# A change to a kernel

A Trainium2 kernel in raw Bass. Each change is traced through the code before it is run; then its result is given, and at the end why.

## The inputs

The reference program's inputs, by name, type and shape:

~~~text
x: float32 [64, 128, 128]
adj: float32 [64, 128, 128]
nodemask: bool [64, 128]
L0_gnn_W1: float32 [128, 128]
L0_gnn_b1: float32 [128]
L0_gnn_W2: float32 [128, 128]
L0_gnn_b2: float32 [128]
L0_gnn_eps: float32 [1]
L1_gnn_W: float32 [128, 256]
L1_gnn_b: float32 [128]
L2_gnn_weight: float32 [128, 128]
L2_gnn_bias: float32 [128]
L3_gnn_W1: float32 [256, 128]
L3_gnn_b1: float32 [128]
L3_gnn_W2: float32 [128, 128]
L3_gnn_b2: float32 [128]
L3_gnn_gamma: float32 [128]
L3_gnn_beta: float32 [128]
~~~

## The kernel

This version passes the check below. Parts that the changes do not touch are left out, as marked.

~~~python
import concourse.bass as bass
from concourse import mybir
from contextlib import ExitStack
from functools import partial
P = 128
B = 64
GROUP = 2
GROUPS = B // GROUP
SLOTS = 4
ROUNDS = GROUPS // SLOTS
PERIOD = 24.2
APART = PERIOD / SLOTS
AGES1 = 4
UNITS = GROUPS
PERIOD3 = 16.6
GW = GROUP * P
ELL = 4
CSR = 2
SLOT_W = ELL * P
CSR_W = CSR * P
# ... lines 21 to 30 left out
def gnn_stack(nc, x_d, a_d, at_d, mask_d, diag_d, front_d, back_d, eps_d, a_g, at_g, out_d):
# ... lines 32 to 41 left out
    with ctx:
        def sb(name, shape, dt=f32):
            return ctx.enter_context(nc.sbuf_tensor(name, shape, dt))
        def sem(name):
            return ctx.enter_context(nc.semaphore(name))
# ... lines 47 to 68 left out
        ident3 = sb("ident3", [P, ELL - 1, P], f32r)
        odd = sb("odd", [P, ELL - 1, P], bf16)
        place = sb("place", [P, ELL])
        listed_i = sb("listed_i", [P, CSR], i32)
        listed = sb("listed", [P, CSR])
# ... lines 74 to 87 left out
        bias3 = sb("bias3", [P, ELL, P], bf16)
# ... lines 89 to 106 left out
        std = [[sb(f"std{l}_{k}", [P, GROUP]) for k in K4] for l in range(3)]
# ... lines 108 to 124 left out
        fits = sb("fits", [P, GROUPS, GROUP * (ELL + CSR)])
# ... lines 126 to 132 left out
        TE = [sb(f"TE{q}", [P, GROUP, ELL - 1, P], f32r) for q in K2]
# ... lines 134 to 136 left out
        S = [sb(f"S{q}", [P, GROUP, CSR_W], f32r) for q in K2]
        T = [sb(f"T{q}", [P, GROUP, CSR_W], f32r) for q in K2]
        ST = [sb(f"ST{q}", [P, GROUP * CSR, P]) for q in K2]
        hE = [sb(f"hE{g}", [P, SLOT_W]) for g in K2]
        hC = sb("hC", [P, GROUP * CSR_W])
        sqE = [sb(f"sqE{g}", [P, ELL, P]) for g in K2]
        sqC = sb("sqC", [P, GROUP * CSR, P])
        unlike = [sb(f"unlike{q}", [P, GROUP, P], bf16) for q in K2]
        ROWS3 = 2 * ELL + GROUP * CSR
        ssum = [sb(f"ssum{q}", [P, ROWS3]) for q in K2]
        esd = [sb(f"esd{q}", [P, ROWS3]) for q in K2]
        erstd = [sb(f"erstd{q}", [P, ROWS3]) for q in K2]
        wE = [sb(f"wE{q}", [P, ROWS3]) for q in K2]
        ym = [sb(f"ym{q}", [P, GROUP, ELL, P]) for q in K2]
        yC = [sb(f"yC{q}", [P, GROUP * CSR, P]) for q in K2]
        half = sb("half", [P, GROUP, 2, P])
        accE = [sb(f"accE{q}", [P, GROUP, P]) for q in K2]
        tot = [sb(f"tot{q}", [P, GROUP, P]) for q in K2]
# ... lines 155 to 161 left out
        y4 = [sb(f"y4{q}", [P, GROUP, P]) for q in K2]
# ... lines 163 to 165 left out
        bank = [ctx.enter_context(nc.psum_tensor(f"bank{n}", [P, 512], f32)) for n in range(8)]
# ... lines 167 to 191 left out
        YC_ps = spans(bank[5])
# ... lines 193 to 208 left out
        aWS, ayn, ahT = ym[0][:, 0, 0:TILES, :], yC[0][:, 0:TILES, :], hE[0][:, 0:CH]
        assum, aesd, aerstd = ssum[0][:, 0:TILES], esd[0][:, 0:TILES], erstd[0][:, 0:TILES]
        aosb, agout, atout, ay4 = accE[0][:, 0, :], tot[0][:, 0, :], tout[0][:, 0, :], y4[0][:, 0, :]
        aA, aAT, rest, nz = (hC[:, i * P:(i + 1) * P] for i in range(4))
        rank, pos32, acc, goff = sqC[:, 0, :], sqC[:, 1, :], sqC[:, 2, :], orstd[1][:, 0:1]
        s_eps = sem("epsilon_loaded")
        s_fill = sem("vector_fills_done")
        s_front = sem("first_constants_loaded")
        s_const = sem("const_loaded")
        s_mask = sem("mask_loaded")
        s_diag = sem("diag_loaded")
        s_setp = sem("pool_setup_done")
        s_diff = sem("diagonal_of_diff")
        s_ident = sem("identities_placed")
        s_v = sem("vector_setup_steps")
        s_scaled = sem("scaled_identity_ready")
        s_bias = sem("biases_split")
        s_tables = sem("edge_tables_ready")
        s_center = sem("layer2_centered")
        x_loaded = [sem(f"x_loaded{k}") for k in K4]
        a_loaded = [sem(f"a_loaded{k}") for k in K4]
        at_loaded = [sem(f"at_loaded{k}") for k in K4]
        names = ["a0_ready", "ai_done", "ad_ready", "sums_psum", "sums_ready", "hole_found", "found_ready", "rdeg_ready", "rsq_ready", "dis0_done", "dis_ready",
                 "ot_ready", "unlike_done", "hT_psum", "hT_ready", "u_psum", "rT_ready", "y_psum",
                 "t0_done", "stats0", "var0", "std0", "rstd0", "x1_ready",
                 "xT_psum", "xT_ready", "p_psum", "p_ready", "q_psum", "z_done",
                 "t1_done", "stats1", "var1", "std1", "rstd1", "x2_ready",
                 "gT_psum", "gT_ready", "o_psum", "xb_ready",
                 "t2_done", "stats2", "var2", "std2", "rstd2", "mean1", "shift1", "x3_ready",
                 "x3T_psum", "x3T_ready", "hh_psum", "hh_ready", "res_ready"]
        s = {n: sem(n) for n in names}
        stored = [sem(f"group_stored{k}") for k in K4]
        ot_stored = [sem(f"ot_stored{k}") for k in K4]
        cnt_ready = sem("cnt_ready")
        count_psum = sem("count_psum")
        most_done = sem("most_done")
        off_ready = sem("off_ready")
        most_ready = sem("most_ready")
        got_loaded = [sem(f"got_loaded{q}") for q in K2]
        gh_loaded = [sem(f"gh_loaded{q}") for q in K2]
        gres_loaded = [sem(f"gres_loaded{q}") for q in K2]
        names3 = ["QT_psum", "TE_ready", "Qp_ready", "begun_ready", "S_psum", "S_ready", "V_psum", "T_ready", "ST_psum", "ST_ready",
                  "split_up", "split_done", "hs_ready", "HE0_psum", "HE1_psum", "HC_psum", "hE0_ready", "hE1_ready", "hC_ready",
                  "YE0_psum", "YE1_psum", "YC_psum", "sqE0_ready", "sqE1_ready", "sqC_ready", "ssE0_ready", "ssE1_ready", "ssC_ready",
                  "esd_ready", "erstd_ready", "wE_ready", "ymE0_ready", "ymE1_ready", "yC_ready", "O_psum", "half_done", "accE_ready",
# ... lines 254 to 259 stand in the diff
                  "ssum_ready", "sd_ready", "rstd_done", "yn_ready", "O_psum", "acc_done", "O_ready", "gamma_done", "t_done", "stats_done",
                  "var_ready", "ostd_ready", "orstd_done", "out_ready"]
        a = {n: b[m] for n, m in zip(anames, names3)}
        a["stored"] = sem("graph_stored")
        def after(engine, name, n):
            engine.wait_ge(a[name], UNITS + n)
        SLOT_STORED = ROUNDS * 2 * 16 + 1
        def staggered(stages, r, counts, ages):
            times = [(at + APART * k, i, k) for i, (at, _) in enumerate(stages) for k in K4]
            for at, i, k in sorted((at % PERIOD, i, k) for at, i, k in times):
                age = int((stages[i][0] + APART * k) // PERIOD)
                assert age < AGES1
                if age in ages:
                    stages[i][1](k, r - age, counts[age][k])
        def count(r):
            return [SLOTS * r + k + 1 for k in K4]
        def is_last(r):
            return isinstance(r, int) and r == ROUNDS - 1
        def rounds(engine, stages, once=(), counted=()):
            def all_counts(r):
                return [count(r - age) for age in range(AGES1)]
            plan = [(at, 0, i, 0, stage) for i, (at, stage) in enumerate(once)]
            for i, (at, stage) in enumerate(stages):
                for k in K4:
# ... lines 284 to 293 left out
        def wait_past(engine, semaphore, n):
            if not isinstance(n, int) or n > 0:
                engine.wait_ge(semaphore, n)
        T3 = {"idx": 0, "T": 2.44, "spu": 3.82, "hs": 6.51, "beg": 7.08, "Qp": 7.27, "rows": 8.02, "spl": 8.21, "kS": 11.23, "V": 11.89,
              "g0": 12.34, "T2": 14.04, "r0": 14.78, "cols": 15.16, "gc": 15.34, "kST": 15.55, "g1": 15.81, "rc": 16.63, "r1": 17.9,
              "m0": 18.3, "mc": 19.24, "s0": 19.26, "m1": 19.31, "sqc": 20.27, "d0": 20.97, "s1": 21.21, "dc": 21.5, "d1": 23.51,
              "std": 23.58, "rec": 24.31, "w": 25.33, "x0": 25.58, "yn": 25.84, "x1": 25.92, "a1": 28.54, "a2": 29.78, "sc": 31.11,
              "tot": 33.56, "gm": 33.91, "rs": 34.76, "st": 35.78, "ag": 37.68, "fstd": 38.76, "frec": 41.49, "om": 43.47, "sh": 46.57,
              "app": 49.01}
        AGES = 4
        START3, EARLY, CATCH, COUNTED = 216.0, 5.0, 25.0, 217.0
        def at_end(u):
            return isinstance(u, int) and u == UNITS - 1
# ... lines 307 to 329 left out
        def units(engine, stages, counted=()):
            last = UNITS // 2 - 1
# ... lines 332 to 346 left out
        def _(sp):
# ... lines 348 to 380 left out
                sp.dma_start(run(gOT[q][:, :, :]), ot_s[bass.ds(u, 1), :, :].rearrange("o p c -> p (o c)")).then_inc(got_loaded[q], 16)
            def load_h(u, q):
                sp.dma_start(run(gH[q][:, :, :]), hh_s[bass.ds(u, 1), :, :].rearrange("o p c -> p (o c)")).then_inc(gh_loaded[q], 16)
            def load_res(u, q):
                sp.dma_start(run(gRES[q][:, :, :]), res_s[bass.ds(u, 1), :, :].rearrange("o p c -> p (o c)")).then_inc(gres_loaded[q], 16)
            def first_units():
                for q in K2:
                    sp.wait_ge(ot_stored[q], 17)
                    load_ot(q, q)
                for q in K2:
                    sp.wait_ge(stored[q], 33)
                    load_h(q, q)
                    load_res(q, q)
            def next_ot(q, u, count):
                if not isinstance(u, int) or u < UNITS - 2:
                    sp.wait_ge(b["QT_psum"], count())
                    load_ot(u + 2, q)
            def next_h(q, u, count):
                if not isinstance(u, int) or u < UNITS - 2:
                    sp.wait_ge(b["split_done"], count())
                    sp.wait_ge(b["hs_ready"], count())
                    load_h(u + 2, q)
            def next_res(q, u, count):
                if not isinstance(u, int) or u < UNITS - 2:
# ... lines 405 to 411 stand in the diff
            edge_stages = [(T3["idx"] + 0.5, next_ot), (max(T3["spl"], T3["hs"]) + 1.5, next_h), (T3["rs"] + 0.8, next_res), (T3["app"] + 1.0, store)]
            rounds(sp, dense_stages)
            passage(dense_stages, edge_stages, once=[(ROUNDS // 2 * PERIOD + PERIOD * 3, first_units)])
            units(sp, edge_stages)
            for k in K4:
                sp.wait_ge(stored[k], SLOT_STORED)
                sp.wait_ge(ot_stored[k], ROUNDS * 16 + 1)
            sp.wait_ge(most_ready, 1)
            fullest = sp.value_load(most_i[0:1, 0:1], min_val=0, max_val=P * P)
            with sp.If(fullest > CAPACITY):
                for q in K2:
                    sp.wait_ge(out_stored[q], UNITS // 2 * 16 + 1)
                def load_adj(g):
                    sp.dma_start(aA[:, :], a_g[bass.ds(g, 1), :, :].rearrange("o p c -> p (o c)")).then_inc(a["A_loaded"], 16)
                load_adj(0)
                with sp.Fori(1, B) as g:
                    after(sp, "counted", g)
                    load_adj(g)
                after(sp, "counted", B)
                def graph(p, h, g):
                    load_adj(g)
                    sp.dma_start(gH[0][:, h, :], hh_s[bass.ds(p, 1), :, h * 2 * P:(h + 1) * 2 * P].rearrange("o p c -> p (o c)")).then_inc(a["in_loaded"], 16)
                    sp.dma_start(aAT[:, :], at_g[bass.ds(g, 1), :, :].rearrange("o p c -> p (o c)")).then_inc(a["in_loaded"], 16)
                    sp.dma_start(gRES[0][:, h, :], res_s[bass.ds(p, 1), :, h * P:(h + 1) * P].rearrange("o p c -> p (o c)")).then_inc(a["res_loaded"], 16)
                    after(sp, "out_ready", g + 1)
                    sp.dma_start(out_d[bass.ds(g, 1), :, :].rearrange("o p c -> p (o c)"), ay4).then_inc(a["stored"], 16)
                every_graph(sp, graph)
                sp.wait_ge(a["stored"], 16 * B + 1)
            for q in K2:
                sp.wait_ge(out_stored[q], UNITS // 2 * 16 + 1)
        @block.gpsimd
        def _(pool):
# ... lines 444 to 453 left out
            nc.gpsimd.iota(listed_i[:, :], pattern=[[P, CSR]], base=0, channel_multiplier=1)
# ... lines 455 to 475 left out
            def scale_adj(k, r, n):
                pool.wait_ge(s["ai_done"], n)
                pool.wait_ge(s["dis_ready"], n)
                nc.gpsimd.tensor_tensor(AD[k][:, :, :], AD[k][:, :, :], spread_cols(dis[:, k, :]), ALU.mult).then_inc(s["ad_ready"], 1)
# ... lines 480 to 494 left out
            def negate_mean(k, r, n):
                pool.wait_ge(s["var1"], n)
                wait_past(pool, s["shift1"], n - SLOTS)
                nc.gpsimd.tensor_tensor(mean1[k][:, :], mv[1][k][:, :, 0], minus[:, :], ALU.mult).then_inc(s["mean1"], 1)
            def make_shift(k, r, n):
# ... lines 500 to 502 left out
                nc.gpsimd.tensor_tensor(shift1[k][:, :], mean1[k][:, :], rstd[1][k][:, :], ALU.mult).then_inc(s["shift1"], 1)
            def add_bias2(k, r, n):
                if isinstance(r, int) and r == 0:
# ... lines 506 to 525 left out
            def add_halves(q, u, count):
                if at_end(u):
# ... lines 528 to 531 left out
            def add_pairs(q, u, count):
                if at_end(u):
# ... lines 534 to 537 left out
            def times_gamma(q, u, count):
                if at_end(u):
                    return
                pool.wait_ge(b["tot_ready"], count())
                nc.gpsimd.tensor_tensor(tot[q][:, :, :], tot[q][:, :, :], spread_rows(C["gamma"]), ALU.mult).then_inc(b["gout_done"], 1)
            def add_residual(q, u, count):
                if at_end(u):
# ... lines 545 to 547 left out
                wait_past(pool, b["out_ready"], count(2))
                nc.gpsimd.tensor_tensor(tout[q][:, :, :], tot[q][:, :, :], gRES[q][:, :, :], ALU.add).then_inc(b["tout_ready"], 1)
            def weights(q, u, count):
                if at_end(u):
                    return
                if isinstance(u, int) and u == 0:
# ... lines 554 to 557 left out
                wait_past(pool, b["yC_ready"], count(2))
                nc.gpsimd.tensor_tensor(wE[q][:, :], erstd[q][:, :], fits[:, bass.ds(u, 1), :].rearrange("p o d -> p (o d)"), ALU.mult).then_inc(b["wE_ready"], 1)
            def out_mean(q, u, count):
                pool.wait_ge(b["omv_ready"], count())
                wait_past(pool, b["oshift_ready"], count(2))
                nc.gpsimd.tensor_tensor(omean[q][:, :], omv[q][:, :, 0], minus[:, :], ALU.mult).then_inc(b["omean_ready"], 1)
            def out_shift(q, u, count):
                pool.wait_ge(b["omean_ready"], count())
                pool.wait_ge(b["orstd_done"], count())
                wait_past(pool, b["out_ready"], count(2))
                nc.gpsimd.tensor_tensor(oshift[q][:, :], omean[q][:, :], orstd[q][:, :], ALU.mult).then_inc(b["oshift_ready"], 1)
            dense_stages = [(3.9, add_scaled), (20.34, add_identity), (20.37, mark_edges), (26.78, find_holes), (28.51, keep_counts), (33.57, negate_mean),
                     (34.21, make_shift), (34.26, guard_root), (35.9, scale_adj), (37.09, add_bias2), (48.2, residual)]
            edge_stages = [(T3["spl"], split_lower), (T3["hs"], add_ends), (T3["a1"], add_halves), (T3["a2"], add_pairs), (T3["gm"], times_gamma),
                      (T3["rs"], add_residual), (T3["w"], weights), (T3["om"], out_mean), (T3["sh"], out_shift)]
# ... lines 573 to 577 left out
            with pool.If(fullest > CAPACITY):
                def graph(p, h, g):
# ... lines 580 to 591 left out
                    nc.gpsimd.tensor_tensor(agout, aosb, C["gamma"], ALU.mult).then_inc(a["gamma_done"], 1)
# ... lines 593 to 597 left out
        def _(act):
# ... lines 599 to 612 left out
            def ln_std(layer):
                def stage(k, r, n):
                    act.wait_ge(s[f"var{layer}"], n)
                    nc.scalar.activation(std[layer][k][:, :], mv[layer][k][:, :, 1], ACT.Sqrt, bias=eps_col[:, 0:1]).then_inc(s[f"std{layer}"], 1)
                return stage
            def evict(src, dst, wait, done, func=ACT.Copy, **kw):
# ... lines 619 to 626 left out
            def keep_sums(k, r, n):
# ... lines 628 to 631 left out
                nc.scalar.activation(sums[:, k, :, :], sums_ps, ACT.Copy).then_inc(s["sums_ready"], 1)
            def apply1(k, r, n):
                act.wait_ge(s["shift1"], n)
                for g in range(GROUP):
                    last = nc.scalar.activation(xn[1][k][:, g, :], t[1][k][:, g, :], ACT.Identity, bias=shift1[k][:, g:g + 1],
                                                scale=rstd[1][k][:, g:g + 1])
                last.then_inc(s["x2_ready"], 1)
            def apply2(k, r, n):
                act.wait_ge(s["rstd2"], n)
                for g in range(GROUP):
                    last = nc.scalar.activation(xn[2][k][:, g, :], t[2][k][:, g, :], ACT.Copy, scale=rstd[2][k][:, g:g + 1])
                last.then_inc(s["x3_ready"], 1)
            def keep_hh(k, r, n):
                act.wait_ge(stored[k], 32 * r + 1)
                act.wait_ge(s["hh_psum"], n)
                nc.scalar.activation(hh[k][:, :, :], hh_ps, ACT.Copy).then_inc(s["hh_ready"], 1)
# ... lines 648 to 650 left out
            def identities():
                nc.scalar.activation(ident3[:, :, :], ident[:, :].unsqueeze(1).to_broadcast([P, ELL - 1, P]), ACT.Copy).then_inc(s_ident, 1)
# ... lines 653 to 658 left out
            def split_upper(q, u, count):
# ... lines 660 to 662 left out
                nc.scalar.activation(gHu[q][:, :, :], gH[q][:, :, :], ACT.Copy).then_inc(b["split_up"], 1)
            def keep_Q(q, u, count):
                if isinstance(u, int) and u == 0:
# ... lines 666 to 671 left out
            def keep_S(q, u, count):
                act.wait_ge(b["S_psum"], count())
                wait_past(act, b["HC_psum"], count(2))
                nc.scalar.activation(S[q][:, :, :], SV_ps, ACT.Copy).then_inc(b["S_ready"], 1)
            def keep_ST(q, u, count):
                act.wait_ge(b["ST_psum"], count())
                wait_past(act, b["O_psum"], count(2))
                nc.scalar.activation(ST[q][:, :, :], ST_ps, ACT.Copy).then_inc(b["ST_ready"], 1)
            def hidden_ell(g):
                def stage(q, u, count):
                    act.wait_ge(b[f"HE{g}_psum"], count())
                    wait_past(act, b[f"YE{g}_psum"], count(1))
                    nc.scalar.activation(hE[g][:, :], HE_ps, ACT.Relu, bias=C["L3_b1"]).then_inc(b[f"hE{g}_ready"], 1)
                return stage
            def hidden_csr(q, u, count):
                act.wait_ge(b["HC_psum"], count())
                wait_past(act, b["YC_psum"], count(1))
                nc.scalar.activation(hC[:, :], run(HC_ps), ACT.Relu, bias=C["L3_b1"]).then_inc(b["hC_ready"], 1)
            def square_ell(g):
                def stage(q, u, count):
                    act.wait_ge(b[f"YE{g}_psum"], count())
                    wait_past(act, b[f"ssE{g}_ready"], count(1))
                    nc.scalar.activation(sqE[g][:, :, :], YE_ps[g], ACT.Square).then_inc(b[f"sqE{g}_ready"], 1)
                return stage
            def square_csr(q, u, count):
                act.wait_ge(b["YC_psum"], count())
                wait_past(act, b["ssC_ready"], count(1))
                nc.scalar.activation(sqC[:, :, :], YC_ps, ACT.Square).then_inc(b["sqC_ready"], 1)
            def spread(q, u, count):
                act.wait_ge(b["ssE0_ready"], count())
                act.wait_ge(b["ssE1_ready"], count())
# ... lines 703 to 727 stand in the diff
            act.wait_ge(most_ready, 1)
            fullest = act.value_load(most_i[0:1, 0:1], min_val=0, max_val=P * P)
            with act.If(fullest > CAPACITY):
                def graph(p, h, g):
                    with act.Fori(0, ALL_CHUNKS) as c:
                        n = g * ALL_CHUNKS + c + 1
                        after(act, "S_psum", n)
                        nc.scalar.activation(aS, aS_ps, ACT.Copy).then_inc(a["S_ready"], 1)
                        after(act, "ST_psum", n)
                        nc.scalar.activation(aST, aST_ps, ACT.Copy).then_inc(a["ST_ready"], 1)
                        after(act, "H_psum", n)
                        nc.scalar.activation(ahT, aH_ps, ACT.Relu, bias=C["L3_b1"]).then_inc(a["hT_ready"], 1)
                        after(act, "Y_psum", n)
                        nc.scalar.activation(asq, aY_ps, ACT.Square).then_inc(a["sq_ready"], 1)
                        after(act, "ssum_ready", n)
                        nc.scalar.activation(aesd, assum, ACT.Sqrt, bias=eps_col[:, 0:1], scale=invp).then_inc(a["sd_ready"], 1)
                        after(act, "rstd_done", n)
                        for i in range(TILES):
                            last = nc.scalar.activation(ayn[:, i, :], aY_ps[:, i, :], ACT.Copy, scale=aerstd[:, i:i + 1])
                        last.then_inc(a["yn_ready"], 1)
                    after(act, "var_ready", g + 1)
                    nc.scalar.activation(ostd[0][:, 0:1], omv[0][:, 0, 1:2], ACT.Sqrt, bias=eps_col[:, 0:1]).then_inc(a["ostd_ready"], 1)
                every_graph(act, graph)
        @block.vector
        def _(dve):
# ... lines 753 to 763 left out
            for i in range(ELL - 1):
                nc.vector.memset(odd[:, i, :], 2.0 * i + 1.0)
            for i in range(ELL):
                nc.vector.memset(place[:, i:i + 1], float(i))
            for i, counter in enumerate(stored + ot_stored + out_stored + [a["stored"]]):
# ... lines 769 to 774 left out
            nc.vector.tensor_scalar(scaled_id[:, :], ident[:, :], w2mean[:, 0:1], None, ALU.mult).then_inc(s_scaled, 1)
# ... lines 776 to 786 left out
            def edge_tables():
# ... lines 788 to 790 left out
                nc.vector.tensor_scalar(edge7[:, :], edge[:, 0:CSR_W], 2.0, 2.0 * ELL - 1.0, ALU.mult, ALU.add)
                nc.vector.scalar_tensor_tensor(tq[:, :], tri[:, :], 2.0, ident[:, :], ALU.mult, ALU.add).then_inc(s_tables, 1)
# ... lines 793 to 795 left out
            def center(row, matrix, row_out, matrix_out):
                nc.vector.tensor_reduce(b2mean[:, :], row, AX.X, ALU.add)
                then(nc.vector.tensor_reduce(w2mean[:, :], matrix, AX.X, ALU.add))
                nc.vector.tensor_scalar(b2mean[:, :], b2mean[:, :], invp, None, ALU.mult)
                then(nc.vector.tensor_scalar(w2mean[:, :], w2mean[:, :], invp, None, ALU.mult))
# ... lines 801 to 807 left out
            def split_layer3():
                split_bias(b2c[:, :], bias3, ELL, 4)
# ... lines 810 to 818 left out
            def layer_norm(layer):
# ... lines 820 to 830 left out
                def ln_rstd(k, r, n):
                    dve.wait_ge(s[f"std{layer}"], n)
                    nc.vector.reciprocal(rstd[layer][k][:, :], std[layer][k][:, :]).then_inc(s[f"rstd{layer}"], 1)
                def ln_apply(k, r, n):
                    dve.wait_ge(s[f"rstd{layer}"], n)
                    for g in range(GROUP):
                        last = nc.vector.tensor_scalar(xn[layer][k][:, g, :], t[layer][k][:, g, :], mv[layer][k][:, g, 0:1],
                                                       rstd[layer][k][:, g:g + 1], ALU.subtract, ALU.mult)
# ... lines 839 to 845 left out
            def sum0(k, r, n):
                dve.wait_ge(x_loaded[k], 16 * r + 16)
                dve.wait_ge(s["y_psum"], n)
                for g in range(GROUP):
                    last = nc.vector.scalar_tensor_tensor(t[0][k][:, g, :], y_ps[:, g, :], mask[:, bass.ds(GROUP * (SLOTS * r + k) + g, 1)],
                                                          X[k][:, g, :], ALU.mult, ALU.add)
# ... lines 852 to 859 left out
            def sum1a(k, r, n):
# ... lines 861 to 863 left out
                for g in range(GROUP):
                    last = nc.vector.scalar_tensor_tensor(z[k][:, g, :], q_ps[:, g, :], rdeg[:, k, g:g + 1],
                                                          own[k][:, g, :], ALU.mult, ALU.add)
# ... lines 867 to 870 left out
            def sum2(k, r, n):
# ... lines 872 to 874 left out
                for g in range(GROUP):
                    last = nc.vector.scalar_tensor_tensor(t[2][k][:, g, :], o_ps[:, g, :], dis[:, k, g:g + 1],
                                                          xb[k][:, g, :], ALU.mult, ALU.add)
# ... lines 878 to 881 left out
            def cast_counts():
# ... lines 883 to 885 left out
                nc.vector.tensor_scalar(cnt[:, :].rearrange("p (u g) -> p u g", g=GROUP), found[:, :, :], float(ELL), 0.0,
                                        ALU.subtract, ALU.max).then_inc(cnt_ready, 1)
                nc.vector.tensor_tensor(fits[:, :, 0:GROUP * ELL].rearrange("p u (g d) -> p u g d", g=GROUP),
                                        place[:, :].unsqueeze(1).unsqueeze(1).to_broadcast([P, GROUPS, GROUP, ELL]),
                                        found[:, :, :].unsqueeze(3).to_broadcast([P, GROUPS, GROUP, ELL]), ALU.is_lt)
            def fullest_graph():
                dve.wait_ge(count_psum, 1)
                nc.vector.tensor_copy(off[:, :], off_ps)
                nc.vector.tensor_scalar(off2[:, :], off_ps, 2.0, None, ALU.mult).then_inc(off_ready, 1)
                nc.vector.tensor_tensor(fits[:, :, GROUP * ELL:ROWS3].rearrange("p u (g c) -> p u g c", g=GROUP),
                                        listed[:, :].unsqueeze(1).unsqueeze(1).to_broadcast([P, GROUPS, GROUP, CSR]),
                                        graph_ps.rearrange("p (u g) -> p u g", g=GROUP).unsqueeze(3).to_broadcast([P, GROUPS, GROUP, CSR]), ALU.is_lt)
# ... lines 898 to 900 left out
                nc.vector.scalar_tensor_tensor(most[0:1, 0:1], most[0:1, 1:2], float(P * P), most[0:1, 0:1], ALU.mult, ALU.add).then_inc(most_done, 1)
                dve.wait_ge(most_done, 2)
                nc.vector.tensor_scalar(most_i[0:1, :], most[0:1, 0:1], float(P * P), 0.0, ALU.min, ALU.max).then_inc(most_ready, 1)
            def spread_last(ap, width=P):
                return ap.unsqueeze(2).to_broadcast([P, ap.shape[1], width])
            def begin(q, u, count):
                if isinstance(u, int) and u == 0:
                    dve.wait_ge(off_ready, 1)
                wait_past(dve, b["ST_psum"], count(2))
                for g in K2:
                    last = nc.vector.tensor_scalar(begun[q][:, g, :], edge[:, 0:CSR_W], off[:, bass.ds(u * GROUP + g, 1)], None, ALU.is_ge)
                last.then_inc(b["begun_ready"], 1)
            def slot_edges(q, u, count):
                dve.wait_ge(b["QT_psum"], count())
                wait_past(dve, b["HE1_psum"], count(2))
                nc.vector.tensor_tensor(TE[q][:, :, :, :], QT_ps.unsqueeze(2).to_broadcast([P, GROUP, ELL - 1, P]),
                                        odd[:, :, :].unsqueeze(1).to_broadcast([P, GROUP, ELL - 1, P]), ALU.is_equal).then_inc(b["TE_ready"], 1)
            def list_edges(q, u, count):
                dve.wait_ge(b["V_psum"], count())
                wait_past(dve, b["HC_psum"], count(2))
                nc.vector.tensor_tensor(T[q][:, :, :], SV_ps, edge7[:, :].unsqueeze(1).to_broadcast([P, GROUP, CSR_W]),
                                        ALU.is_equal).then_inc(b["T_ready"], 1)
            def sums_ell(g):
                def stage(q, u, count):
                    dve.wait_ge(b[f"sqE{g}_ready"], count())
                    wait_past(dve, b["esd_ready"], count(2))
                    nc.vector.tensor_reduce(ssum[q][:, g * ELL:(g + 1) * ELL], sqE[g][:, :, :], AX.X, ALU.add).then_inc(b[f"ssE{g}_ready"], 1)
                return stage
            def sums_csr(q, u, count):
                dve.wait_ge(b["sqC_ready"], count())
# ... lines 931 to 936 stand in the diff
                if at_end(u):
                    dve.wait_ge(b["erstd_ready"], count())
                    wait_past(dve, b["yC_ready"], count(2))
                    dve.wait_ge(b["wE_ready"], count(1))
                    nc.vector.tensor_tensor(wE[q][:, :], erstd[q][:, :], fits[:, u, :], ALU.mult).then_inc(b["wE_ready"], 1)
            def weigh_ell(g):
                def stage(q, u, count):
                    dve.wait_ge(b["wE_ready"], count())
                    wait_past(dve, b["half_done"], count(2))
                    nc.vector.tensor_tensor(ym[q][:, g, :, :], YE_ps[g], spread_last(wE[q][:, g * ELL:(g + 1) * ELL]), ALU.mult).then_inc(b[f"ymE{g}_ready"], 1)
                    if at_end(u) and g == 1:
                        last_ends(q, u, count)
                        total(q, u, count)
# ... lines 950 to 955 stand in the diff
            def last_ends(q, u, count):
                dve.wait_ge(b["ymE0_ready"], count())
                dve.wait_ge(b["ymE1_ready"], count())
                dve.wait_ge(b["accE_ready"], count(1))
                nc.vector.tensor_tensor(half[:, :, :, :], ym[q][:, :, 0:2, :], ym[q][:, :, 2:4, :], ALU.add).then_inc(b["half_done"], 1)
                dve.wait_ge(b["half_done"], count())
                nc.vector.tensor_tensor(accE[q][:, :, :], half[:, :, 0, :], half[:, :, 1, :], ALU.add).then_inc(b["accE_ready"], 1)
            def last_sums(q, u, count):
                dve.wait_ge(b["tot_ready"], count())
                dve.wait_ge(b["tout_ready"], count(1))
                nc.vector.tensor_tensor(tot[q][:, :, :], tot[q][:, :, :], C["gamma"].unsqueeze(1).to_broadcast([P, GROUP, P]), ALU.mult).then_inc(b["gout_done"], 1)
                dve.wait_ge(b["gout_done"], count())
                dve.wait_ge(gres_loaded[q], (u - q) * 8 + 16)
                nc.vector.tensor_tensor(gRES[q][:, :, :], tot[q][:, :, :], gRES[q][:, :, :], ALU.add).then_inc(b["tout_ready"], 1)
            def total(q, u, count):
                dve.wait_ge(b["O_psum"], count())
                dve.wait_ge(b["accE_ready"], count())
                wait_past(dve, b["tout_ready"], count(2))
                nc.vector.tensor_tensor(tot[q][:, :, :], O_ps, accE[q][:, :, :], ALU.add).then_inc(b["tot_ready"], 1)
            def out_stats(q, u, count):
                dve.wait_ge(b["tout_ready"], count())
                for g in K2:
                    last = nc.vector.bn_stats(ostats[q][:, g, :], (gRES if at_end(u) else tout)[q][:, g, :])
                last.then_inc(b["ostats_done"], 1)
            def out_var(q, u, count):
                dve.wait_ge(s_const, 16)
                dve.wait_ge(b["ostats_done"], count())
                wait_past(dve, b["ostd_ready"], count(2))
                wait_past(dve, b["omean_ready"], count(2))
                for g in K2:
                    last = nc.vector.bn_aggr(omv[q][:, g, :], ostats[q][:, g, :])
                last.then_inc(b["omv_ready"], 1)
            def out_rstd(q, u, count):
                dve.wait_ge(b["ostd_ready"], count())
                wait_past(dve, b["out_ready"], count(2))
# ... lines 991 to 1003 stand in the diff
            def middle_var(q, u, count):
                if not at_end(u):
                    out_var(q, u, count)
                if isinstance(u, int) and u == UNITS - 2:
                    out_stats(q + 1, u + 1, lambda d=0: count(d - 1))
                    out_var(q + 1, u + 1, lambda d=0: count(d - 1))
            dense_stages = [(5.48, find_flaws), (14.94, sum0), (15.62, stats0), (16.57, var0), (19.4, rstd0), (20.43, apply0), (26.49, degrees), (27.21, sum1a),
                     (28.48, sum1b), (30.57, stats1), (31.6, inverse_root), (31.93, var1), (32.89, rstd1), (39.51, sum2),
# ... lines 1012 to 1018 stand in the diff
            dve.wait_ge(most_ready, 1)
            fullest = dve.value_load(most_i[0:1, 0:1], min_val=0, max_val=P * P)
            with dve.If(fullest > CAPACITY):
                dve.wait_ge(b["oshift_ready"], UNITS)
                nc.vector.tensor_scalar(edge1[:, :], edge[:, :], 1.0, None, ALU.add)
                def mark(n):
                    after(dve, "A_loaded", 16 * n)
                    nc.vector.tensor_scalar(nz[:, :], aA[:, :], 0.0, None, ALU.not_equal).then_inc(a["nz_done"], 1)
                    after(dve, "nz_done", n)
                with dve.Fori(0, B) as g:
                    mark(g + 1)
                    nc.vector.tensor_reduce(cntf[:, bass.ds(g, 1)], nz[:, :], AX.X, ALU.add).then_inc(a["counted"], 1)
                after(dve, "counted", B)
                nc.vector.tensor_copy(cnt[:, :], cntf[:, :]).then_inc(a["cnt_ready"], 1)
                after(dve, "off_psum", 1)
                nc.vector.tensor_copy(off[:, :], aoff_ps).then_inc(a["off_ready"], 1)
                after(dve, "off_ready", 1)
                def graph(p, h, g):
                    mark(g + (B + 1))
                    nc.vector.tensor_copy(goff[:, :], off[:, bass.ds(g, 1)])
                    nc.vector.memset(acc[:, :], 0.0)
                    nc.vector.tensor_tensor_scan(rank[:, :], nz[:, :], zeros[:, :], 0.0, ALU.add, ALU.add).then_inc(a["rank_done"], 1)
                    after(dve, "rank_done", g + 1)
                    nc.vector.scalar_tensor_tensor(pos32[:, :], rank[:, :], goff[:, 0:1], nz[:, :], ALU.add, ALU.mult).then_inc(a["shifted"], 1)
                    with dve.Fori(0, ALL_CHUNKS) as c:
# ... lines 1044 to 1053 left out
                        nc.vector.tensor_tensor(aWS, aM_ps, aST, ALU.mult).then_inc(a["WS_ready"], 1)
# ... lines 1055 to 1061 left out
                        after(dve, "O_psum", n)
# ... lines 1063 to 1074 left out
                    nc.vector.tensor_scalar(ay4, atout, omv[0][:, 0, 0:1], orstd[0][:, 0:1], ALU.subtract, ALU.mult).then_inc(a["out_ready"], 1)
                every_graph(dve, graph)
        @block.tensor
        def _(pe):
# ... lines 1079 to 1093 left out
            def mlp0a(k, r, n):
                if isinstance(r, int) and r == 0:
# ... lines 1096 to 1104 left out
            def mlp0b(k, r, n):
                if isinstance(r, int) and r == 0:
# ... lines 1107 to 1117 left out
            def project1(k, r, n):
                if isinstance(r, int) and r == 0:
# ... lines 1120 to 1131 left out
            def project2(k, r, n):
                if isinstance(r, int) and r == 0:
# ... lines 1134 to 1152 left out
            def indices(q, u, count):
                if isinstance(u, int) and u == 0:
# ... lines 1155 to 1162 left out
            def start_rows(q, u, count):
                if isinstance(u, int) and u == 0:
# ... lines 1165 to 1174 left out
            def start_columns(q, u, count):
                pe.wait_ge(b["T_ready"], count())
                for i in range(GROUP * CSR):
                    g, c = i // CSR, i % CSR
                    last = nc.tensor.matmul(ST_ps[:, i, :], begun[q][:, g, c * P:(c + 1) * P], diff[:, :], start=True, stop=True)
                last.then_inc(b["ST_psum"], 1)
            def gather_ell(g):
                def stage(q, u, count):
                    pe.wait_ge(b["split_done"], count())
                    pe.wait_ge(b["TE_ready"], count())
                    if isinstance(u, int) and u == 0:
# ... lines 1186 to 1198 left out
            def gather_csr(q, u, count):
                pe.wait_ge(b["split_done"], count())
                pe.wait_ge(b["T_ready"], count())
                if isinstance(u, int) and u == 0:
# ... lines 1203 to 1209 left out
                last.then_inc(b["HC_psum"], 1)
            def project(ps, hidden, tiles, done):
                nc.tensor.matmul(run(ps), ones_b[:, :], run(bias3[:, :, :]), start=True, stop=False)
                for i in range(tiles):
                    last = nc.tensor.matmul(ps[:, i, :], hidden[:, i * P:(i + 1) * P], w2c[:, :], start=False, stop=i == tiles - 1)
                last.then_inc(b[done], 1)
            def mlp_ell(g):
                def stage(q, u, count):
                    if isinstance(u, int) and u == 0:
                        pe.wait_ge(s["z_done"] if g == 0 else s["sums_ready"], GROUPS)
                        pe.wait_ge(s_bias, 3)
                        pe.wait_ge(most_done, 1)
                    pe.wait_ge(b[f"hE{g}_ready"], count())
                    wait_past(pe, b[f"ymE{g}_ready"], count(1))
                    project(YE_ps[g], hE[g], ELL, f"YE{g}_psum")
                return stage
            def mlp_csr(q, u, count):
                if isinstance(u, int) and u == 0:
                    pe.wait_ge(s["t2_done"], GROUPS)
                pe.wait_ge(b["hC_ready"], count())
                wait_past(pe, b["yC_ready"], count(1))
                project(YC_ps, hC, GROUP * CSR, "YC_psum")
            def scatter(q, u, count):
                if isinstance(u, int) and u == 0:
                    pe.wait_ge(s["hh_ready"], GROUPS)
                pe.wait_ge(b["yC_ready"], count())
                pe.wait_ge(b["ST_ready"], count())
                wait_past(pe, b["tot_ready"], count(1))
                for g in K2:
                    for c in range(CSR):
                        last = nc.tensor.matmul(O_ps[:, g, :], ST[q][:, g * CSR + c, :], yC[q][:, g * CSR + c, :], start=c == 0, stop=c == CSR - 1)
                last.then_inc(b["O_psum"], 1)
            dense_stages = [(5.87, hidden0), (7.19, mlp0a), (12.19, mlp0b), (21.57, count_row), (22.18, turn1), (24.73, project1), (36.61, aggregate2),
                     (38.48, project2), (49.49, turn3), (54.26, project3)]
            edge_stages = [(T3["idx"], indices), (T3["rows"], start_rows), (T3["V"], place_rows), (T3["cols"], start_columns), (T3["g0"], gather_ell(0)),
                      (T3["g1"], gather_ell(1)), (T3["gc"], gather_csr), (T3["m0"], mlp_ell(0)), (T3["m1"], mlp_ell(1)), (T3["mc"], mlp_csr),
                      (T3["sc"], scatter)]
            rounds(pe, dense_stages)
            pe.wait_ge(s_ident, 1)
            passage(dense_stages, edge_stages, once=[(COUNTED + 0.8, count_graphs)])
            units(pe, edge_stages)
            pe.wait_ge(most_ready, 1)
            fullest = pe.value_load(most_i[0:1, 0:1], min_val=0, max_val=P * P)
            with pe.If(fullest > CAPACITY):
                after(pe, "cnt_ready", 1)
                nc.tensor.matmul(aoff_ps, tri[:, :], cnt[:, :], start=True, stop=True).then_inc(a["off_psum"], 1)
                def graph(p, h, g):
                    with pe.Fori(0, ALL_CHUNKS) as c:
                        n = g * ALL_CHUNKS + c + 1
                        after(pe, "begun_ready", n)
                        nc.tensor.matmul(aS_ps, diff[:, :], abegun, start=True, stop=True).then_inc(a["S_psum"], 1)
                        for i in range(TILES):
# ... lines 1262 to 1288 left out
                        last.then_inc(a["O_psum"], 1)
# ... lines 1290 to 1323 left out
~~~

## The check

Each version is built for the chip and then run in the instruction-level simulator with its race detector on. The run must end, and the outputs must be finite and agree with the reference within bounds. A version can fail by a data race, a semaphore race, a deadlock, NaN or inf, wrong values, a read of memory that it has not written, or a refusal by the build. The simulator fills memory that was never written with NaN and refuses most reads of bytes that still belong to an earlier tile.

## Change 1, to the kernel above

~~~diff
--- before.py
+++ after.py
@@ -254,6 +254,7 @@
                   "tot_ready", "gout_done", "tout_ready", "ostats_done", "omv_ready", "omean_ready", "ostd_ready", "orstd_done", "oshift_ready", "out_ready"]
         b = {n: sem("u_" + n) for n in names3}
         out_stored = [sem(f"out_stored{q}") for q in K2]
+        last_ready = sem("last_ready")
         anames = ["A_loaded", "nz_done", "counted", "cnt_ready", "off_psum", "off_ready", "in_loaded", "res_loaded", "split_up", "split_done",
                   "at_high", "at_rest", "at_middle", "at_split", "rank_done", "shifted", "pos_ready", "begun_ready", "S_psum", "S_ready",
                   "ST_psum", "ST_ready", "V_psum", "T_ready", "T16_ready", "H_psum", "hT_ready", "M_psum", "WS_ready", "Y_psum", "sq_ready",
@@ -405,7 +406,12 @@
                     sp.wait_ge(b["tout_ready"], count())
                     load_res(u + 2, q)
             def store(q, u, count):
-                sp.wait_ge(b["out_ready"], count())
+                if isinstance(u, int) and u == UNITS - 2:
+                    return
+                if at_end(u):
+                    sp.wait_ge(last_ready, 1)
+                else:
+                    sp.wait_ge(b["out_ready"], count())
                 sp.dma_start(out_d[bass.ds(u * GROUP, GROUP), :, :].rearrange("g p f -> p g f"), (gRES if at_end(u) else y4)[q][:, :, :]).then_inc(out_stored[q], 16)
             dense_stages = [(24.2, next_a), (25.28, next_x), (25.66, next_at), (26.27, keep(ot, ot_s, "ot_ready", ot_stored)),
                      (58.51, keep(res, res_s, "res_ready", stored)), (69.62, keep(hh, hh_s, "hh_ready", stored))]
@@ -703,25 +709,40 @@
                 act.wait_ge(b["ssC_ready"], count())
                 wait_past(act, b["erstd_ready"], count(2))
                 nc.scalar.activation(esd[q][:, :], ssum[q][:, :], ACT.Sqrt, bias=eps_col[:, 0:1], scale=invp).then_inc(b["esd_ready"], 1)
+                if at_end(u):
+                    act.wait_ge(b["wE_ready"], count())
+                    wait_past(act, b["O_psum"], count(2))
+                    act.wait_ge(b["yC_ready"], count(1))
+                    for i in range(GROUP * CSR):
+                        last = nc.scalar.activation(yC[q][:, i, :], YC_ps[:, i, :], ACT.Copy, scale=wE[q][:, 2 * ELL + i:2 * ELL + i + 1])
+                    last.then_inc(b["yC_ready"], 1)
             def out_std(q, u, count):
+                if isinstance(u, int) and u == UNITS - 2:
+                    apply_out(1 - q, u - 1, lambda d=0: count(d + 1))
                 act.wait_ge(b["omv_ready"], count())
                 wait_past(act, b["orstd_done"], count(2))
                 nc.scalar.activation(ostd[q][:, :], omv[q][:, :, 1], ACT.Sqrt, bias=eps_col[:, 0:1]).then_inc(b["ostd_ready"], 1)
+            def middle_apply(q, u, count):
+                if not (isinstance(u, int) and u in (UNITS - 3, UNITS - 1)):
+                    apply_out(q, u, count)
             def apply_out(q, u, count):
-                if at_end(u):
-                    return
                 act.wait_ge(b["oshift_ready"], count())
                 act.wait_ge(out_stored[q], (u - q) * 8 + 1)
                 for g in K2:
                     last = nc.scalar.activation(y4[q][:, g, :], tout[q][:, g, :], ACT.Identity, bias=oshift[q][:, g:g + 1],
                                                 scale=orstd[q][:, g:g + 1])
+                    if isinstance(u, int) and u == UNITS - 2 and g == 0:
+                        last.then_inc(b["out_ready"], 1)
                 last.then_inc(b["out_ready"], 1)
+                if isinstance(u, int) and u == UNITS - 2:
+                    act.wait_ge(b["out_ready"], UNITS)
+                    act.dma_start(out_d[u * GROUP:(u + 1) * GROUP, :, :].rearrange("g p f -> p g f"), y4[q][:, :, :]).then_inc(out_stored[q], 16)
             dense_stages = [(6.13, keep_hT), (9.59, relu_u), (18.14, ln_std(0)), (22.88, keep_xT), (25.51, keep_sums), (26.81, keep_p), (29.16, root_rowsum),
                      (32.43, ln_std(1)), (34.71, apply1), (37.63, keep_gT), (44.5, ln_std(2)), (46.32, apply2), (51.26, keep_x3T),
                      (54.46, keep_hh)]
             edge_stages = [(T3["spu"], split_upper), (T3["Qp"], keep_Q), (T3["kS"], keep_S), (T3["kST"], keep_ST), (T3["r0"], hidden_ell(0)),
                       (T3["r1"], hidden_ell(1)), (T3["rc"], hidden_csr), (T3["s0"], square_ell(0)), (T3["s1"], square_ell(1)),
-                      (T3["sqc"], square_csr), (T3["std"], spread), (T3["fstd"], out_std), (T3["app"], apply_out)]
+                      (T3["sqc"], square_csr), (T3["std"], spread), (T3["fstd"], out_std), (T3["app"], middle_apply)]
             rounds(act, dense_stages, once=[(PERIOD, identities)])
             passage(dense_stages, edge_stages)
             units(act, edge_stages)
@@ -931,6 +952,9 @@
                 wait_past(dve, b["esd_ready"], count(2))
                 nc.vector.tensor_reduce(ssum[q][:, 2 * ELL:ROWS3], sqC[:, :, :], AX.X, ALU.add).then_inc(b["ssC_ready"], 1)
             def invert(q, u, count):
+                if at_end(u):
+                    out_rstd(q, u - 2, lambda d=0: count(d + 2))
+                    total(1 - q, u - 1, lambda d=0: count(d + 1))
                 dve.wait_ge(b["esd_ready"], count())
                 wait_past(dve, b["wE_ready"], count(2))
                 nc.vector.reciprocal(erstd[q][:, :], esd[q][:, :]).then_inc(b["erstd_ready"], 1)
@@ -950,6 +974,8 @@
                         last_sums(q, u, count)
                 return stage
             def weigh_csr(q, u, count):
+                if at_end(u):
+                    return
                 dve.wait_ge(b["wE_ready"], count())
                 wait_past(dve, b["O_psum"], count(2))
                 nc.vector.tensor_tensor(yC[q][:, :, :], YC_ps, spread_last(wE[q][:, 2 * ELL:ROWS3]), ALU.mult).then_inc(b["yC_ready"], 1)
@@ -991,13 +1017,15 @@
                 nc.vector.reciprocal(orstd[q][:, :], ostd[q][:, :]).then_inc(b["orstd_done"], 1)
                 if at_end(u):
                     dve.wait_ge(b["orstd_done"], count())
-                    dve.wait_ge(b["out_ready"], count(1))
                     for g in K2:
                         last = nc.vector.tensor_scalar(gRES[q][:, g, :], gRES[q][:, g, :], omv[q][:, g, 0:1], orstd[q][:, g:g + 1], ALU.subtract, ALU.mult)
-                    last.then_inc(b["out_ready"], 1)
+                    last.then_inc(last_ready, 1)
             def middle_total(q, u, count):
-                if not at_end(u):
+                if not (isinstance(u, int) and u >= UNITS - 2):
                     total(q, u, count)
+            def middle_rstd(q, u, count):
+                if not (isinstance(u, int) and u == UNITS - 3):
+                    out_rstd(q, u, count)
             def middle_stats(q, u, count):
                 if not at_end(u):
                     out_stats(q, u, count)
@@ -1012,7 +1040,7 @@
                      (41.27, stats2), (42.85, var2), (44.78, rstd2)]
             edge_stages = [(T3["beg"], begin), (T3["T"], slot_edges), (T3["T2"], list_edges), (T3["d0"], sums_ell(0)), (T3["d1"], sums_ell(1)), (T3["dc"], sums_csr),
                       (T3["rec"], invert), (T3["x0"], weigh_ell(0)), (T3["x1"], weigh_ell(1)), (T3["yn"], weigh_csr),
-                      (T3["tot"], middle_total), (T3["st"], middle_stats), (T3["ag"], middle_var), (T3["frec"], out_rstd)]
+                      (T3["tot"], middle_total), (T3["st"], middle_stats), (T3["ag"], middle_var), (T3["frec"], middle_rstd)]
             rounds(dve, dense_stages, once=[(21, split_layer1), (22, center_layer2), (26, center_layer3), (26.1, diagonal_flaws), (72, split_layer3)], counted=(1, 2, 3))
             passage(dense_stages, edge_stages, once=[(COUNTED, cast_counts), (COUNTED + 1.2, fullest_graph)])
             units(dve, edge_stages, counted=range(-8, 1))
~~~

### Trace

1. Hunks, in order.
 - A new semaphore `last_ready`.
 - SP `store`: returns at u=30, waits `last_ready` at u=31, else `out_ready`; source `gRES[1]` at the end.
 - ACT `spread`: at u=31 it also writes `yC[1]` from `YC_ps` (bank 5), scaled by `wE[1]`.
 - ACT `out_std`: at u=30 it first runs `apply_out(1, 29)`. `middle_apply` skips 29 and 31. `apply_out(30)` increments `out_ready` twice and starts a DMA from the ACT queue on `out_stored[0]`.
 - DVE `invert(31)`: runs `out_rstd(1, 29)` and `total(0, 30)` first.
 - DVE `weigh_csr(31)` is dropped.
 - DVE `out_rstd(31)`: loses its `out_ready` wait and increments `last_ready`.
 - `middle_total` skips 30 and 31; `middle_rstd` skips 29; stage lists are renamed.

2. Counts. UNITS = 32 and `count(d)` is u+1-d, as the existing `lambda d=0: count(d - 1)` for unit 31 called from unit 30 implies. In `invert(31)`, `count(d + 2)` is 30-d and `count(d + 1)` is 31-d, right for units 29 and 30. In `out_std(30)`, `count(d + 1)` is 30-d, right for 29. The q arguments are 1, 0 and 1, matching the parity.

3. Are 29 and 30 Python ints where the new tests run? The body of `units` is left out. With PERIOD3 = 16.6 and q=1 shifted by half a period (8.3, as the T3 table suggests), `app` of unit 29 is at 57.31 (age 3, trip 17), `frec` of 29 at 49.79 (age 2, trip 16), `out_std(30)` at 38.76 (trip 17). The pair loop ends before trip 15, so these fall in the peeled end, like the existing `u == UNITS - 2` test in `middle_var`. No duplicate or missing unit shows.

4. `out_ready` total. Units 0..29 give 30. Unit 30 gives 31 at g=0 and 32 at g=1; unit 31 gives none. The map `a = {n: b[m]...}` with `UNITS + n` needs each shared semaphore at 32 at the end; `zip` stops before `out_ready`, which is at 32 too. Can a wait be met by the half-done 31? Waits that remain: `add_residual(30)` for 29, `out_shift(31)` for 30, `out_rstd(31)` for 30, `store(29)` for 30. None asks for 31, and `act.wait_ge(b["out_ready"], UNITS)` needs both increments. Each of the two activations carries one `then_inc`. Closed.

5. The ACT store. `act.wait_ge(out_stored[q], (u - q) * 8 + 1)` is 241 for u=30: the initial 1 plus 15 stores of 16 for units 0..28, so the SP increments on that semaphore are complete before the ACT one. The DMA reads `y4[0]` after the wait for 32, so both halves are written; being on the same engine alone would not suffice, and the wait is there. The end is 1 + 16·16 = 257, the `UNITS // 2 * 16 + 1` SP waits for. Rows 60..61 are those of `u * GROUP`. A plain DMA from ACT is a legal HWDGE issuer according to the Trainium skill (DMA: Bandwidth & Descriptors).

6. `store(31)`. `last_ready` starts at zero, one increment on the g=1 `tensor_scalar`, one wait for 1. DVE is strict FIFO in the Trainium skill (TensorE page, engine queue depths), so the last instruction's increment covers g=0, the pattern used throughout. `out_stored[1]` receives unit 31's 16. The dropped `out_ready` wait ordered two engines' increments of one semaphore; DVE no longer increments it. The data it touches, `gRES[1]`, `omv[1]`, `orstd[1]`, is not touched by unit 30's apply. `orstd[1]` is rewritten after `wait_past(dve, b["out_ready"], count(2))` = 30, after apply 29 read it.

7. Unit 31's `yC`. ACT waits `wE_ready` 32 (DVE's write at the end of `invert`), `O_psum` 30 (scatter of unit 29 is done with `yC[1]`), `yC_ready` 31 (DVE's last increment). Thus the ACT increment to 32 follows all the DVE ones, and `scatter(31)` waits 32. `YC_ps` for unit 31 was awaited by `square_csr(31)` at phase 11.97 of trip 16, ahead of `spread(31)` at 15.28. Who else touches bank 5 then? `mlp_csr(31)` is complete, and DVE's `weigh_csr(31)` returns, so no two engines share the bank. The scale `wE[q][:, 8+i:9+i]` is a [P,1] fp32 SBUF operand, the form `apply2` uses with Copy; columns 8..11 lie within ROWS3 = 12.

8. Does ACT blocking in `spread(31)` close a cycle? ACT waits for `wE` 32, which DVE produces after `out_rstd(29)`, `total(30)` and the inversion.
 - `out_rstd(29)` needs `ostd_ready` 30 from ACT `out_std(29)`, phase 13.86, before 15.28; and `out_ready` 28 from `apply_out(27)`, phase 7.51.
 - `total(30)` needs `O_psum` 31: `scatter(30)`, phase 14.51, wants `yC_ready` 31 (DVE phase 9.24) and `tot_ready` 30 (`total(29)`, phase 8.66). It needs `accE_ready` 31 from Pool at 13.18, whose `ym` inputs DVE wrote before. It needs `tout_ready` 29, unit 28.
 - The inversion needs `esd_ready` 32, incremented in `spread(31)` before its new waits.
 `apply_out(28)` at 15.81 lies behind the block; `add_residual(30)` wants its `out_ready` 29, but no item above wants `add_residual(30)`. No cycle.

9. `apply_out(29)` ahead of `out_std(30)`: it wants `oshift_ready` 30 from Pool at trip 17, phase 5.07. Pool wants `orstd_done` 30, already done in `invert(31)`; had that remained at phase 16.59 of trip 16 it would also precede. Pool's earlier `add_residual(30)` wants `out_ready` 29, from ACT once unblocked. The DVE side, `last_sums(31)`, wants `tout_ready` 31, the same Pool instruction. `out_var(31)` wants `omean_ready` 30 from Pool phase 1.97, and `ostd_ready` 30. None waits for `out_std(30)`. It ends.

10. The remaining end: `out_std(30)` leads to `out_rstd(30)` (phase 8.29), then `out_shift(30)`; `out_std(31)` (13.86) wants `omv_ready` 32 and `orstd_done` 30; `apply_out(30)` follows at 15.81 and wants `oshift_ready` 31. SP's `store(29)` wants 30, reached in `apply_out(29)`; that apply wants `out_stored[1]` at 28·8+1 = 225, from `store(27)` in trip 16. `out_shift(31)` wants `orstd_done` 32, on DVE. All are fed.

11. `total(30)` early: it reads `O_ps` and writes `tot[0]`; `tout_ready` 29 proves unit 28's users done, and `scatter(31)` still waits `tot_ready` 31. `tot_ready` then rises 31, 32 in DVE order, since `total(31)` is in `weigh_ell(31)`, later. `oshift[1]` is rewritten only after `out_ready` 30.

12. The overflow branch: SP waits 257 on both stores before loading `gH[0]`, and `ay4`, `ayn` use slot 0 whose last readers are covered by that wait and by `O_psum`. Semaphore names printed number about 150, against the 256 on the core, of which some are reserved.

13. Weighing: no fault found. The riskiest access is ACT's write of `yC[1]`, closed by `wait_past(act, b["O_psum"], count(2))` and `act.wait_ge(b["yC_ready"], count(1))`; next is ACT's store, closed by its waits for 241 and 32. The residual doubt is the unseen `units` order, assumed by time. The forecast is a pass.

Verdict before the run: it passes the check (chance of passing: 83 in 100).

### Result

The version passed the check.

## Why change 1 passed

A near version failed with a data race:

~~~text
PsumBankConflict: PSUM bank conflict (core 0): DVE READ(bank5) and the earlier Activation READ(bank5) both use PSUM bank 5, partitions 0-31, and nothing orders them: the earlier instruction is Activation instruction #994 and engine DVE is only synchronized with Activation instructions through #992.
Prior Instruction I-3693 : ACT Activation out=[dt.float32@yC1_set+384:[[512, 128], [1, 128]]] in=[dt.float32@bank5_set+384:[[512, 128], [1, 128]], 0, dt.float32@wE1_set+11:[[12, 128], [1, 1]], 0] func=ActivationFunctionType.Copy  update:S[yA_ready]++1
[cut]
~~~

From that version to this one:

~~~diff
--- before.py
+++ after.py
@@ -255,5 +255,5 @@
         b = {n: sem("u_" + n) for n in names3}
         out_stored = [sem(f"out_stored{q}") for q in K2]
-        last_ready, yA_ready = sem("last_ready"), sem("yA_ready")
+        last_ready = sem("last_ready")
         anames = ["A_loaded", "nz_done", "counted", "cnt_ready", "off_psum", "off_ready", "in_loaded", "res_loaded", "split_up", "split_done",
                   "at_high", "at_rest", "at_middle", "at_split", "rank_done", "shifted", "pos_ready", "begun_ready", "S_psum", "S_ready",
@@ -713,7 +713,8 @@
                     act.wait_ge(b["wE_ready"], count())
                     wait_past(act, b["O_psum"], count(2))
-                    for i in range(2, GROUP * CSR):
+                    act.wait_ge(b["yC_ready"], count(1))
+                    for i in range(GROUP * CSR):
                         last = nc.scalar.activation(yC[q][:, i, :], YC_ps[:, i, :], ACT.Copy, scale=wE[q][:, 2 * ELL + i:2 * ELL + i + 1])
-                    last.then_inc(yA_ready, 1)
+                    last.then_inc(b["yC_ready"], 1)
             def out_std(q, u, count):
                 if isinstance(u, int) and u == UNITS - 2:
@@ -974,8 +975,9 @@
                 return stage
             def weigh_csr(q, u, count):
+                if at_end(u):
+                    return
                 dve.wait_ge(b["wE_ready"], count())
                 wait_past(dve, b["O_psum"], count(2))
-                n = 2 if at_end(u) else GROUP * CSR
-                nc.vector.tensor_tensor(yC[q][:, 0:n, :], YC_ps[:, 0:n, :], spread_last(wE[q][:, 2 * ELL:2 * ELL + n]), ALU.mult).then_inc(b["yC_ready"], 1)
+                nc.vector.tensor_tensor(yC[q][:, :, :], YC_ps, spread_last(wE[q][:, 2 * ELL:ROWS3]), ALU.mult).then_inc(b["yC_ready"], 1)
             def last_ends(q, u, count):
                 dve.wait_ge(b["ymE0_ready"], count())
@@ -1260,6 +1262,4 @@
                     pe.wait_ge(s["hh_ready"], GROUPS)
                 pe.wait_ge(b["yC_ready"], count())
-                if at_end(u):
-                    pe.wait_ge(yA_ready, 1)
                 pe.wait_ge(b["ST_ready"], count())
                 wait_past(pe, b["tot_ready"], count(1))
~~~

The place most easily broken is PSUM bank 5 at u=31, where the work on `YC_ps` moves from DVE to ACT. In the near version both engines read it: ACT took `for i in range(2, GROUP * CSR)` and DVE took `YC_ps[:, 0:n, :]` with n=2, both gated by `wE_ready`, with nothing ordering one against the other. The message names that pair: the ACT read, instruction #994, at `bank5_set+384` (i=3, updating `yA_ready`), and a DVE read of bank 5, partitions 0-31, whose own line is cut. Disjoint columns do not help: the PSUM page of the Trainium skill says any two engines on one bank and quadrant at the same time collide, reads against reads included.

In this version `weigh_csr` begins `if at_end(u): return`, so DVE never reads bank 5 for unit 31, and ACT reads all four 128-column tiles. DVE's read for unit 30 was already ordered before them: `mlp_csr(31)` waits `yC_ready` 31 before it writes the bank, and `square_csr(31)` on ACT waits for that write. `act.wait_ge(b["yC_ready"], count(1))` asks for the same 31, the increment of that very DVE instruction. The same wait puts ACT's increment to 32 after DVE's 31 on the shared semaphore, and `scatter(31)` waits `yC_ready` 32. `O_psum` 30 frees `yC[1]` from `scatter(29)`.

On a chip. No chip run of this version is shown, and a pass in the simulator leaves that open.

The trace in hindsight. The forecast was right; step 7 decided it, with the `weigh_csr` return and the wait for `yC_ready` 31. It rightly credits that wait with ordering the increments; DVE's bank 5 read for unit 30 was already ordered through `mlp_csr(31)`, which the step does not spell out.

Step 6's "one increment on the g=1 `tensor_scalar`, one wait for 1" recounts correctly, as do 241 and 257 in step 5. 

Steps 3, 8, 9 and 10, and the phases in step 7, rest on the left-out body of `units`: trips and phases came from T3 and PERIOD3, with an assumed half-period shift. The pass settles that no deadlock, duplicated unit or missed unit arises in the simulator. Step 12's overflow branch is not known to have been run.

To carry over. When the last unit's read of a PSUM bank moves to another engine, check that the old engine's read of that bank is removed or ordered, as by a semaphore, even for disjoint columns or two reads, and that increments of a shared semaphore stay ordered where a wait counts only some of them.
